# Reordering the software-pipelined attention stages on the tensor, scalar and vector engines, and unrolling the expert loops

A Trainium2 kernel in raw Bass, reviewed for correctness before it was run.

## The reference

~~~python
import numpy as np
import jax
import jax.numpy as jnp
def _softmax(x, axis=-1):
    return jax.nn.softmax(x, axis=axis)
def _gelu(x):
    return jax.nn.gelu(x, approximate=True)
def _silu(x):
    return jax.nn.silu(x)
def _sigmoid(x):
    return jax.nn.sigmoid(x)
def _layernorm(x, axis=-1, eps=1e-05):
    m = jnp.mean(x, axis=axis, keepdims=True)
    v = jnp.var(x, axis=axis, keepdims=True)
    return (x - m) / jnp.sqrt(v + eps)
def _scatter_add(tgt, idx, src, axis=0):
    return tgt.at[idx].add(src)
def _segment_sum(src, seg, n):
    return jax.ops.segment_sum(src, seg, n)
kernel_name = 'mk_macaron_d1_jaxref_r8_90a7e0'
def setup_inputs(seed: int=0):
    np.random.seed(seed)
    _w = jnp.asarray
    def _L0_attn_setup():
        import jax, jax.numpy as jnp
        import numpy as np
        N_HEAD = 16
        EPS = 1e-05
        ROPE_BASE = 10000.0
        key = jax.random.key(seed)
        ks = jax.random.split(key, 6)
        B, T, C = (2, 256, 128)
        s = 0.02
        return {'x': jax.random.normal(ks[0], (B, T, C), dtype=jnp.float32), 'wq': jax.random.normal(ks[1], (C, C), dtype=jnp.float32) * s, 'wk': jax.random.normal(ks[2], (C, C), dtype=jnp.float32) * s, 'wv': jax.random.normal(ks[3], (C, C), dtype=jnp.float32) * s, 'wproj': jax.random.normal(ks[4], (C, C), dtype=jnp.float32) * s, 'g_rms': jnp.ones((C // N_HEAD,), dtype=jnp.float32)}
    _L0_attn_in = _L0_attn_setup()
    def _L0_ffn_setup():
        import jax, jax.numpy as jnp
        import numpy as np
        D_MODEL, D_FF, N_EXP = (128, 512, 8)
        key = jax.random.key(seed)
        ks = jax.random.split(key, 8)
        s = lambda fan_in: 1.0 / np.sqrt(fan_in)
        x = jax.random.normal(ks[0], (4, 256, D_MODEL), dtype=jnp.float32)
        Wr = jax.random.uniform(ks[1], (N_EXP, D_MODEL), jnp.float32, -s(D_MODEL), s(D_MODEL))
        br = jax.random.uniform(ks[2], (N_EXP,), jnp.float32, -s(D_MODEL), s(D_MODEL))
        W1 = jax.random.uniform(ks[3], (N_EXP, D_FF, D_MODEL), jnp.float32, -s(D_MODEL), s(D_MODEL))
        b1 = jax.random.uniform(ks[4], (N_EXP, D_FF), jnp.float32, -s(D_MODEL), s(D_MODEL))
        W2 = jax.random.uniform(ks[5], (N_EXP, D_MODEL, D_FF), jnp.float32, -s(D_FF), s(D_FF))
        b2 = jax.random.uniform(ks[6], (N_EXP, D_MODEL), jnp.float32, -s(D_FF), s(D_FF))
        return {'x': x, 'Wr': Wr, 'br': br, 'W1': W1, 'b1': b1, 'W2': W2, 'b2': b2}
    _L0_ffn_in = _L0_ffn_setup()
    _d = {'L0_attn_x': _L0_attn_in['x'], 'L0_attn_wq': _L0_attn_in['wq'], 'L0_attn_wk': _L0_attn_in['wk'], 'L0_attn_wv': _L0_attn_in['wv'], 'L0_attn_wproj': _L0_attn_in['wproj'], 'L0_attn_g_rms': _L0_attn_in['g_rms'], 'L0_ffn_Wr': _L0_ffn_in['Wr'], 'L0_ffn_br': _L0_ffn_in['br'], 'L0_ffn_W1': _L0_ffn_in['W1'], 'L0_ffn_b1': _L0_ffn_in['b1'], 'L0_ffn_W2': _L0_ffn_in['W2'], 'L0_ffn_b2': _L0_ffn_in['b2']}
    _x0 = _d['L0_attn_x']
    _d['L0_attn_x'] = jax.random.normal(jax.random.fold_in(jax.random.key(seed), 1), (16, 256, 128), dtype=_x0.dtype)
    del _x0
    return _d
def reference(L0_attn_x, L0_attn_wq, L0_attn_wk, L0_attn_wv, L0_attn_wproj, L0_attn_g_rms, L0_ffn_Wr, L0_ffn_br, L0_ffn_W1, L0_ffn_b1, L0_ffn_W2, L0_ffn_b2):
    def _L0_attn_ref(x, wq, wk, wv, wproj, g_rms):
        import jax, jax.numpy as jnp
        import numpy as np
        N_HEAD = 16
        EPS = 1e-05
        ROPE_BASE = 10000.0
        B, T, C = x.shape
        H = N_HEAD
        hd = C // H
        q = (x @ wq.T).reshape(B, T, H, hd)
        k = (x @ wk.T).reshape(B, T, H, hd)
        v = (x @ wv.T).reshape(B, T, H, hd)
        def rms(t):
            var = jnp.mean(t * t, axis=-1, keepdims=True) + EPS
            return g_rms * (t * jax.lax.rsqrt(var))
        q, k = (rms(q), rms(k))
        inv_freq = 1.0 / ROPE_BASE ** (jnp.arange(0, hd, 2, dtype=jnp.float32) / hd)
        freqs = jnp.outer(jnp.arange(T, dtype=jnp.float32), inv_freq)
        cos = jnp.cos(freqs).astype(jnp.bfloat16).astype(jnp.float32)[None, :, None, :]
        sin = jnp.sin(freqs).astype(jnp.bfloat16).astype(jnp.float32)[None, :, None, :]
        def rope(u):
            d = hd // 2
            u1, u2 = (u[..., :d], u[..., d:])
            return jnp.concatenate([u1 * cos + u2 * sin, -u1 * sin + u2 * cos], axis=-1)
        q, k = (rope(q), rope(k))
        qh = q.transpose(0, 2, 1, 3)
        kh = k.transpose(0, 2, 1, 3)
        vh = v.transpose(0, 2, 1, 3)
        scale = 1.0 / jnp.sqrt(jnp.float32(hd))
        scores = jnp.einsum('bhtd,bhsd->bhts', qh, kh) * scale + 1.0
        attn = jax.nn.softmax(scores, axis=-1)
        y = jnp.einsum('bhts,bhsd->bhtd', attn, vh)
        y = y.transpose(0, 2, 1, 3).reshape(B, T, C)
        return y @ wproj.T
    def _L0_ffn_ref(x, Wr, br, W1, b1, W2, b2):
        import jax, jax.numpy as jnp
        import numpy as np
        D_MODEL, D_FF, N_EXP = (128, 512, 8)
        B, S, D = x.shape
        xf = x.reshape(-1, D)
        logits = xf @ Wr.T + br
        expert_idx = jnp.argmax(logits, axis=-1)
        h = jax.nn.relu(jnp.einsum('td,efd->etf', xf, W1) + b1[:, None, :])
        y = jnp.einsum('etf,edf->etd', h, W2) + b2[:, None, :]
        out = y[expert_idx, jnp.arange(xf.shape[0])]
        return out.reshape(B, S, D)
    x = L0_attn_x
    x = x + 0.5 * _L0_ffn_ref(_layernorm(x, axis=-1), L0_ffn_Wr, L0_ffn_br, L0_ffn_W1, L0_ffn_b1, L0_ffn_W2, L0_ffn_b2)
    x = x + _L0_attn_ref(_layernorm(x, axis=-1), L0_attn_wq, L0_attn_wk, L0_attn_wv, L0_attn_wproj, L0_attn_g_rms)
    x = x + 0.5 * _L0_ffn_ref(_layernorm(x, axis=-1), L0_ffn_Wr, L0_ffn_br, L0_ffn_W1, L0_ffn_b1, L0_ffn_W2, L0_ffn_b2)
    return x
_drawn_inputs = setup_inputs
def setup_inputs(seed=0):
    import zlib
    import numpy as np
    out = dict(_drawn_inputs(seed))
    spreads = {'L0_attn_g_rms': (1.0, 0.6)}
    factors = {'L0_attn_wq': 6.196, 'L0_attn_wk': 8.0, 'L0_attn_wv': 5.443, 'L0_attn_wproj': 5.307}
    for name, (base, spread) in spreads.items():
        noise = np.random.default_rng([zlib.crc32(name.encode()), seed]).standard_normal(out[name].shape)
        drawn = base * np.exp(spread * noise) if base else spread * noise
        out[name] = jnp.asarray(drawn.astype(out[name].dtype))
    for name, factor in factors.items():
        out[name] = (out[name] * factor).astype(out[name].dtype)
    return out
~~~

## The kernel before

This version passed the check below.

Parts that the change does not touch are left out, as marked.

~~~python
import concourse.bass as bass
from concourse import mybir
from contextlib import ExitStack
import numpy as np
P = 128
SEQ_TILES = 2
N_SEQ = 16
N_TILES = N_SEQ * SEQ_TILES
T = SEQ_TILES * P
N_HEAD = 16
HD = P // N_HEAD
N_EXP = 8
D_FF = 512
FC = D_FF // P
EPS = 1e-5
S_TILES = N_TILES + N_EXP - 1
CH = 4
N_CHUNK = N_TILES // CH
GH = 4
N_GRP = N_HEAD // GH
SPLIT = 3 * HD
def program(nc, x, wqkvT, wpT, g_rms, wrT, br, w1T, b1, w2T, b2,
            ident, before, ones, expert_rank, tile_start, rope_cos, rope_sin, out):
    F32, F32R, I32 = mybir.dt.float32, mybir.dt.float32r, mybir.dt.int32
    ALU, ACT, AX = mybir.AluOpType, mybir.ActivationFunctionType, mybir.AxisListType.X
    ds = bass.ds
    sorted_x = nc.dram_tensor("sorted_x", [S_TILES * P, P], F32).ap()
    sorted_y = nc.dram_tensor("sorted_y", [S_TILES * P, P], F32).ap()
# ... lines 29 to 33 left out
    with ctx:
        def sb(name, shape, dt=F32):
            return ctx.enter_context(nc.sbuf_tensor(name, shape, dt))
        def pb(name, shape=(P, 512), dt=F32):
            return ctx.enter_context(nc.psum_tensor(name, list(shape), dt))
        def sem(name):
            return ctx.enter_context(nc.semaphore(name))
        X = sb("X", [P, N_TILES, P])
        XN = sb("XN", [P, N_TILES, P])
# ... lines 43 to 50 left out
        I = sb("I", [P, P])
# ... lines 52 to 87 left out
        V = sb("V", [P, N_TILES, P])
# ... lines 89 to 106 left out
        PS = pb("PS", [P, 8, 512])
# ... lines 108 to 173 left out
        N_ALL = N_SEQ * N_GRP
        def after(n, first):
            return not (isinstance(n, int) and n < first)
        def attention(eng, step):
            def static(n):
                return lambda d: [(n + d, (n + d) % N_GRP, (n + d) // N_GRP)] if 0 <= n + d < N_ALL else []
            for n in range(-3, N_ALL + 4):
                step(static(n))
        N_STEP = S_TILES // 3
        @block.sync
        def _(sp):
# ... lines 185 to 195 left out
            def experts(k):
                if k == 0:
                    sp.wait_ge(pad_in, 32)
                sp.wait_ge(scattered, 16 * N_TILES * (k + 1))
                def load(t, u, wait=True):
                    if wait:
                        sp.wait_ge(xsT_ps, k * S_TILES + t - 2)
                    sp.dma_start(Xs[:, u, :], sorted_x_tiles[:, ds(t, 1), :].squeeze(1)).then_inc(xs_in[u], 16)
                def store(t, u):
                    sp.wait_ge(y_ready, k * S_TILES + t + 1)
                    sp.dma_start(sorted_y_tiles[:, ds(t, 1), :].squeeze(1), Ys[:, u, :]).then_inc(y_out[u], 16)
                for u in range(3):
                    load(u, u, wait=False)
                with sp.Fori(1, N_STEP) as i:
                    for u in range(3):
# ... lines 211 to 214 left out
            experts(0)
            def step(at):
                for m, g, b in at(2):
                    sp.wait_ge(nmaxT_ready, m + 1)
# ... lines 219 to 226 left out
        def _(pool):
            pool.dma_start(sorted_x[0:N_TILES * P, :], x).then_inc(pad_in, 16)
            pool.dma_start(sorted_x[N_TILES * P:S_TILES * P, :], x[0:(S_TILES - N_TILES) * P, :]).then_inc(pad_in, 16)
            nc.gpsimd.memset(HiLo[:, :, :, :, :, 3, :].bitcast(F32), 0.0).then_inc(const_done, 1)
            nc.gpsimd.memset(Vg[:], 0.0).then_inc(const_done, 1)
# ... lines 232 to 245 left out
            def gather(k):
                for u in range(3):
                    pool.wait_ge(y_out[u], 16 * N_STEP * (k + 1))
                for j in range(N_TILES):
                    pool.indirect_dma_start(
# ... lines 251 to 270 left out
            def split(m, g, b):
# ... lines 272 to 284 left out
                if after(m, 7):
                    pool.wait_ge(yu_ps, m - 6)
                pool.wait_ge(hi_ready, m + 1)
                for qk, lo in ((0, 1), (1, 2)):
# ... lines 289 to 291 left out
            def v_group(n, g, b):
                if isinstance(n, int) and n >= 4:
                    pool.wait_ge(yu_ps, n - 3)
                nc.gpsimd.tensor_copy(Vg[:, g, :, :, 0:HD],
                                      V[:, ds(SEQ_TILES * b, SEQ_TILES), GH * HD * g:GH * HD * (g + 1)]
                                      .rearrange("p t (h d) -> p t h d", d=HD)).then_inc(vg_ready, 1)
            def step(at):
                for m in at(3):
                    split(*m)
# ... lines 301 to 307 left out
        def _(pe):
# ... lines 309 to 317 left out
            def route(k):
                base = 2 * N_CHUNK * k
                for c in range(N_CHUNK + 1):
                    if c < N_CHUNK:
                        transpose_chunk(c, base)
                    if c >= 1:
                        pe.wait_ge(xnT_ready, base + c)
                        for u in range(CH):
                            j = CH * (c - 1) + u
                            last = nc.tensor.matmul(PS[:, 2, j * N_EXP:(j + 1) * N_EXP],
                                                    XnT[:, (c - 1) % 2, u * P:(u + 1) * P], Wr[:],
                                                    start=True, stop=True)
                        last.then_inc(logits_ps, 1)
                pe.wait_ge(totals_ready, k + 1)
                tot = Seen[:, N_TILES - 1, :]
                nc.tensor.matmul(PS[:, 3, 0:N_EXP], Before[:], tot, start=True, stop=True)
                nc.tensor.matmul(PS[:, 3, N_EXP:2 * N_EXP], Ones[:], tot, start=True, stop=True).then_inc(counts_ps, 1)
            def experts(k):
                K0 = k * S_TILES
                def x_transpose(t, u, third):
                    pe.wait_ge(xs_in[u], 16 * (k * N_STEP + 1) + 16 * third)
                    if later(t, 1):
                        pe.wait_ge(xsT_ready, K0 + t)
                    nc.tensor.transpose(PS[:, 0, 0:P], Xs[:, u, :], I[:]).then_inc(xsT_ps, 1)
                def up(t, u):
                    e = pe.value_load(ExpI[0:1, ds(t, 1)], min_val=0, max_val=N_EXP - 1)
                    pe.wait_ge(xsT_ready, K0 + t + 1)
                    if later(t, 3):
                        pe.wait_ge(h_ready, K0 + t - 2)
                    nc.tensor.matmul(PS[:, 1 + u, :], XsT[:, u, :], W1[:, ds(e * D_FF, D_FF)],
                                     start=True, stop=True).then_inc(h_ps, 1)
                def h_transpose(t, u):
                    pe.wait_ge(h_ready, K0 + t + 1)
# ... lines 351 to 356 left out
                def down(t, u):
                    e = pe.value_load(ExpI[0:1, ds(t, 1)], min_val=0, max_val=N_EXP - 1)
                    pe.wait_ge(hT_ready, K0 + t + 1)
                    if later(t, 1):
                        pe.wait_ge(y_ready, K0 + t)
                    for c in range(FC):
                        last = nc.tensor.matmul(PS[:, 7, 0:P], HsT[:, u, c * P:(c + 1) * P],
                                                W2[:, ds(e * D_FF + c * P, P)], start=(c == 0), stop=(c == FC - 1))
                    last.then_inc(y_ps, 1)
                def later(t, lag):
                    return not (isinstance(t, int) and K0 + t < lag)
                if k == 0:
                    pe.wait_ge(w_in, 16 * 9)
                pe.wait_ge(slots_ready, k + 1)
                def step(s, u, third, static):
                    if not static or 0 <= s - 1 < S_TILES:
                        up(s - 1, (u - 1) % 3)
                    if not static or 0 <= s - 3 < S_TILES:
                        down(s - 3, u)
                    if not static or 0 <= s - 2 < S_TILES:
                        h_transpose(s - 2, (u - 2) % 3)
                    if not static or s < S_TILES:
                        x_transpose(s, u, third)
                for s in range(6):
                    step(s, s % 3, s // 3, True)
                with pe.Fori(2, N_STEP) as i:
                    for u in range(3):
                        step(3 * i + u, u, i, False)
                for s in range(S_TILES, S_TILES + 3):
                    step(s, s % 3, 0, True)
            route(0)
            experts(0)
            for c in range(N_CHUNK + 1):
                if c < N_CHUNK:
                    transpose_chunk(c, N_CHUNK)
                if c >= 1:
                    pe.wait_ge(xnT_ready, N_CHUNK + c)
                    for half in range(2):
                        b = 2 * (c - 1) + half
                        if b >= 2:
                            pe.wait_ge(nrm_ready, b - 1)
                            pe.wait_ge(v_ready, b - 1)
                        for tt in range(SEQ_TILES):
                            u = SEQ_TILES * half + tt
                            last = nc.tensor.matmul(PS[:, 2 + u, 0:3 * P],
                                                    XnT[:, (c - 1) % 2, u * P:(u + 1) * P], Wqkv[:],
                                                    start=True, stop=True)
                        last.then_inc(qkv_ps, 1)
            def qk_transpose(m, g, b):
                pe.wait_ge(hilo_ready, m + 1)
                for qk in range(2):
                    if after(m, 1):
                        pe.wait_ge(smax_ready, 4 * m - 1 + qk)
                    elif qk == 0:
                        pe.wait_ge(xnT_ready, 2 * N_CHUNK)
# ... lines 412 to 414 left out
                    last.then_inc(qkT_ps, 1)
            def max_scores(m, g, b, h):
                if h == 0:
                    pe.wait_ge(qkT_ready, 2 * m + 2)
                if h >= 2:
                    pe.wait_ge(smax_ready, 4 * m + h - 1)
                rows = slice(32 * h, 32 * h + SPLIT)
                for tt in range(SEQ_TILES):
                    last = nc.tensor.matmul(PS[:, h % 2, tt * T:(tt + 1) * T], QkT[rows, g, 0, tt * P:(tt + 1) * P],
                                            QkT[rows, g, 1, :], start=True, stop=True)
                last.then_inc(smax_ps, 1)
            def max_transpose(m, g, b):
                pe.wait_ge(nmax_ready, m + 1)
                if g in (2, 3):
                    if after(m, 5):
                        pe.wait_ge(yn_ready, m - 4)
                elif g == 0:
                    if after(b, 2):
                        pe.wait_ge(ynT_ready, b - 1)
                elif after(b, 2):
                    pe.wait_ge(x_attn, b - 1)
                for tt in range(SEQ_TILES):
                    last = nc.tensor.transpose(PS[0:GH, 7, tt * P:(tt + 1) * P], Nmax[:, g, tt, :], I[:])
                last.then_inc(nmaxT_ps, 1)
            def scores(n, g, b, pair):
                if pair == 0:
                    pe.wait_ge(max_in[g], 16 * b + 16)
                if after(n, 1):
                    pe.wait_ge(exp_ready, 2 * n + pair - 1)
                for c in range(SEQ_TILES):
                    for h in (2 * pair, 2 * pair + 1):
                        rows = slice(32 * h, 32 * h + SPLIT + 1)
                        last = nc.tensor.matmul(PS[:, 2 + h, c * T:(c + 1) * T], QkT[rows, g, 1, c * P:(c + 1) * P],
                                                QkT[rows, g, 0, :], start=True, stop=True)
                last.then_inc(score_ps, 1)
            def values(n, g, b):
                pe.wait_ge(exp_ready, 2 * n + 2)
                pe.wait_ge(vg_ready, n + 1)
                if after(n, 1):
                    pe.wait_ge(yu_ready, n)
                for c in range(SEQ_TILES):
                    for h in range(GH):
                        last = nc.tensor.matmul(PS[32 * h:32 * h + 32, 6, 0:T], Vg[:, g, c, h, :],
                                                Pt[:, g % 2, h, c, :], start=(c == 0), stop=(c == SEQ_TILES - 1))
                last.then_inc(yu_ps, 1)
            def y_transpose(n, g, b):
                pe.wait_ge(yu_ready, n + 1)
                if not isinstance(n, int) or n + 4 < N_ALL:
                    pe.wait_ge(nmaxT_ready, n + 5)
# ... lines 464 to 468 left out
                    pe.wait_ge(yn_ready, n)
                for tt in range(SEQ_TILES):
                    last = nc.tensor.transpose(PS[:, 7, tt * P:(tt + 1) * P], YuT[:, g % 2, tt * P:(tt + 1) * P], I[:])
                last.then_inc(yb_ps, 1)
            def yn_transpose(b):
                pe.wait_ge(yn_ready, 4 * b + 4)
                for tt in range(SEQ_TILES):
                    last = nc.tensor.transpose(PS[:, 7, tt * P:(tt + 1) * P], Yn[:, tt, :], I[:])
                last.then_inc(ynT_ps, 1)
            def project(n, b):
                pe.wait_ge(ynT_ready, b + 1)
                if not isinstance(n, int) or n - 3 < N_SEQ * N_GRP:
                    pe.wait_ge(yn_ready, n - 2)
                for tt in range(SEQ_TILES):
                    last = nc.tensor.matmul(PS[:, 7, tt * P:(tt + 1) * P], YnT[:, tt * P:(tt + 1) * P], Wp[:],
                                            start=True, stop=True)
                last.then_inc(proj_ps, 1)
            def step(at):
                for m in at(3):
                    qk_transpose(*m)
                for n in at(0):
                    scores(*n, 0)
                    scores(*n, 1)
                for m in at(3):
                    max_scores(*m, 0)
                    max_scores(*m, 1)
                for n in at(-1):
                    values(*n)
                for m in at(3):
                    max_scores(*m, 2)
                    max_scores(*m, 3)
                for n, g, b in at(-3):
                    if g == 3:
                        yn_transpose(b)
                for n, g, b in at(-4):
                    if g == 3:
                        project(n + 4, b)
                for m in at(2):
                    max_transpose(*m)
                for n in at(-2):
                    y_transpose(*n)
            attention(pe, step)
            route(1)
            experts(1)
        @block.scalar
        def _(act):
            def copy(dst, src):
                return nc.scalar.activation(dst, src, ACT.Copy)
            def normalise_and_transpose(f):
                act.wait_ge(ln_var, f + 1)
                nc.scalar.activation(Std[:], Var[:], ACT.Sqrt).then_inc(ln_std, 1)
                for c in range(N_CHUNK):
                    n = f * N_CHUNK + c
                    act.wait_ge(xnT_ps, n + 1)
                    if c >= 2:
                        if f == 1:
                            act.wait_ge(qkv_ps, 2 * (c - 1))
                        else:
                            act.wait_ge(logits_ps, (f // 2) * N_CHUNK + c - 1)
                    copy(XnT[:, c % 2, :], PS[:, c % 2, :]).then_inc(xnT_ready, 1)
                    if f == 1:
                        for b in (2 * c - 2, 2 * c - 1):
# ... lines 531 to 539 left out
            def squares(b):
                act.wait_ge(qkv_ps, b + 1)
                if b >= 2:
                    act.wait_ge(ss_sum, b - 1)
                src = PS[:, 2 + 2 * (b % 2):4 + 2 * (b % 2), :]
                nc.scalar.activation(Sq[:, b % 2], src[:, :, 0:2 * P], ACT.Square).then_inc(sq_ready, 1)
                copy(V[:, SEQ_TILES * b:SEQ_TILES * b + SEQ_TILES, :], src[:, :, 2 * P:3 * P]).then_inc(v_ready, 1)
            def deviation(b):
                act.wait_ge(ss_ready, b + 1)
                nc.scalar.activation(Rr[:, b % 2], Ss[:, b % 2], ACT.Sqrt).then_inc(rms_std, 1)
            def experts(k):
                K0 = k * S_TILES
                def later(t, lag):
                    return not (isinstance(t, int) and K0 + t < lag)
                def x_evacuate(t, u):
                    act.wait_ge(xsT_ps, K0 + t + 1)
                    if later(t, 3):
                        act.wait_ge(h_ps, K0 + t - 2)
                    copy(XsT[:, u, :], PS[:, 0, 0:P]).then_inc(xsT_ready, 1)
                def relu(t, u):
                    act.wait_ge(hT_ps, K0 + t + 1)
                    if later(t, 3):
                        act.wait_ge(y_ps, K0 + t - 2)
                    nc.scalar.activation(HsT[:, u, :], PS[:, 4 + u, :], ACT.Relu).then_inc(hT_ready, 1)
                def step(s, u, static):
                    if not static or 0 <= s - 2 < S_TILES:
                        relu(s - 2, (u - 2) % 3)
                    if not static or s < S_TILES:
                        x_evacuate(s, u)
                for s in range(6):
                    step(s, s % 3, True)
                with act.Fori(2, N_STEP) as i:
                    for u in range(3):
                        step(3 * i + u, u, False)
                for s in range(S_TILES, S_TILES + 2):
                    step(s, s % 3, True)
            normalise_and_transpose(0)
            experts(0)
            normalise_and_transpose(1)
            def step(at):
                for m, g, b in at(3):
                    for qk in range(2):
                        act.wait_ge(qkT_ps, 2 * m + 1 + qk)
                        if qk == 0 and after(m, 4):
                            act.wait_ge(score_ps, 2 * (m - 3))
                        copy(QkT[:, g, qk, :], PS[:, qk, 0:T]).then_inc(qkT_ready, 1)
                for n, g, b in at(0):
                    for pair in range(2):
                        act.wait_ge(score_ps, 2 * n + pair + 1)
                        if pair == 0 and after(n, 2):
                            act.wait_ge(yu_ps, n - 1)
                        nc.scalar.activation(Pt[:, g % 2, 2 * pair:2 * pair + 2, :, :].rearrange("p h c t -> p (h c t)"),
                                             PS[:, 2 + 2 * pair:4 + 2 * pair, :].rearrange("p h t -> p (h t)"),
                                             ACT.Exp).then_inc(exp_ready, 1)
                for n, g, b in at(-1):
                    act.wait_ge(yu_ps, n + 1)
                    if after(n, 2):
                        act.wait_ge(yb_ps, n - 1)
                    copy(YuT[:, g % 2, :], PS[:, 6, 0:T]).then_inc(yu_ready, 1)
                for n, g, b in at(-3):
                    if g == 3:
                        act.wait_ge(ynT_ps, b + 1)
                        if after(b, 1):
                            act.wait_ge(proj_ps, b)
                        copy(YnT[:], PS[:, 7, 0:T]).then_inc(ynT_ready, 1)
                for m, g, b in at(2):
                    act.wait_ge(nmaxT_ps, m + 1)
                    nc.scalar.activation(NmaxT[:, g, :], PS[0:GH, 7, 0:T], ACT.Copy, bias=1.0).then_inc(nmaxT_ready, 1)
            attention(act, step)
            normalise_and_transpose(2)
            experts(1)
        @block.vector
        def _(dve):
            def link(ins):
                links[0] += 1
                ins.then_inc(step_done, 1)
                dve.wait_ge(step_done, links[0])
            links = [0]
            tt_, ts_ = nc.vector.tensor_tensor, nc.vector.tensor_scalar
            def layernorm(f):
                with dve.Fori(0, N_CHUNK) as c:
                    for u in range(CH):
                        last = nc.vector.bn_stats(St[:, ds(CH * c + u, 1), :].squeeze(1), X[:, ds(CH * c + u, 1), :].squeeze(1))
                    last.then_inc(stats_done, 1)
                dve.wait_ge(stats_done, N_CHUNK * (f + 1))
                tt_(Mean[:], St[:, :, 1], St[:, :, 4], ALU.add)
                tt_(Dm[:], St[:, :, 1], St[:, :, 4], ALU.subtract)
                link(tt_(Var[:], St[:, :, 2], St[:, :, 5], ALU.add))
                ts_(Mean[:], Mean[:], 0.5, None, ALU.mult)
                link(tt_(Dm[:], Dm[:], Dm[:], ALU.mult))
                link(nc.vector.scalar_tensor_tensor(out=Var[:], in0=Dm[:], scalar=P / 4.0, in1=Var[:],
                                                    op0=ALU.mult, op1=ALU.add))
                ts_(Var[:], Var[:], 1.0 / P, EPS, ALU.mult, ALU.add).then_inc(ln_var, 1)
                dve.wait_ge(ln_std, f + 1)
                link(nc.vector.reciprocal(Rstd[:], Std[:]))
                with dve.Fori(0, N_CHUNK) as c:
                    for u in range(CH):
                        j = ds(CH * c + u, 1)
                        last = ts_(XN[:, j, :].squeeze(1), X[:, j, :].squeeze(1), Mean[:, j], Rstd[:, j],
                                   ALU.subtract, ALU.mult)
                    last.then_inc(xn_ready, 1)
            def route(k):
# ... lines 642 to 645 left out
                logits = PS[:, 2, 0:N_TILES * N_EXP].rearrange("p (j e) -> p j e", e=N_EXP)
                link(tt_(Lg[:], logits, over_tiles(Br[:]), ALU.add))
                link(nc.vector.tensor_reduce(Mx[:], Lg[:], AX, ALU.max))
                link(tt_(Hot[:], Lg[:], over_experts(Mx[:]), ALU.is_ge))
                link(tt_(Lg[:], Hot[:], over_tiles(Rank[:]), ALU.mult))
                link(nc.vector.tensor_reduce(Mx[:], Lg[:], AX, ALU.max))
                link(tt_(Hot[:], over_tiles(Rank[:]), over_experts(Mx[:]), ALU.is_equal))
                for e in range(N_EXP):
                    last = nc.vector.tensor_tensor_scan(Seen[:, :, e], OneCol[:], Hot[:, :, e], 0.0, ALU.mult, ALU.add)
                last.then_inc(totals_ready, 1)
                dve.wait_ge(counts_ps, k + 1)
                link(ts_(PadI[:], PS[:, 3, N_EXP:2 * N_EXP], float(P - 1), None, ALU.add))
                shift = P.bit_length() - 1
                link(ts_(PadI[:], PadI[:], shift, shift, ALU.logical_shift_right, ALU.logical_shift_left))
                link(nc.vector.tensor_copy(Pad[:], PadI[:]))
                link(nc.vector.tensor_tensor_scan(End[:], OneCol[:, 0:N_EXP], Pad[:], 0.0, ALU.mult, ALU.add))
                link(tt_(Base[:], End[:], Pad[:], ALU.subtract))
                link(tt_(Base[:], Base[:], PS[:, 3, 0:N_EXP], ALU.add))
                link(tt_(Seen[:], Seen[:], over_tiles(Base[:]), ALU.add))
                link(tt_(Seen[:], Seen[:], Hot[:], ALU.mult))
                link(nc.vector.tensor_reduce(SlotF[:], Seen[:], AX, ALU.add))
                ts_(SlotI[:], SlotF[:], -1.0, None, ALU.add)
                shape_t = [1, S_TILES, N_EXP]
                link(tt_(ExpC[:], End[0:1, :].unsqueeze(1).to_broadcast(shape_t),
                         Start[:].unsqueeze(2).to_broadcast(shape_t), ALU.is_le))
                link(nc.vector.tensor_reduce(ExpF[:], ExpC[:], AX, ALU.add))
                ts_(ExpI[:], ExpF[:], float(N_EXP - 1), None, ALU.min).then_inc(slots_ready, 1)
            def experts(k):
                K0 = k * S_TILES
                def later(t, lag):
                    return not (isinstance(t, int) and K0 + t < lag)
                def hidden(t, u):
                    e = dve.value_load(ExpI[0:1, ds(t, 1)], min_val=0, max_val=N_EXP - 1)
                    dve.wait_ge(h_ps, K0 + t + 1)
                    if later(t, 3):
                        dve.wait_ge(hT_ps, K0 + t - 2)
                    tt_(Hs[:, u, :], PS[:, 1 + u, :], B1[:, ds(e * D_FF, D_FF)], ALU.add).then_inc(h_ready, 1)
                def output(t, u, third):
                    e = dve.value_load(ExpI[0:1, ds(t, 1)], min_val=0, max_val=N_EXP - 1)
                    dve.wait_ge(y_ps, K0 + t + 1)
                    if later(t, 3):
                        dve.wait_ge(y_out[u], 16 * (k * N_STEP) + 16 * third)
                    tt_(Ys[:, u, :], PS[:, 7, 0:P], B2[:, ds(e * P, P)], ALU.add).then_inc(y_ready, 1)
                def step(s, u, third, static):
                    if not static or 0 <= s - 1 < S_TILES:
                        hidden(s - 1, (u - 1) % 3)
                    if not static or 0 <= s - 3 < S_TILES:
                        output(s - 3, u, third)
                if k == 0:
                    dve.wait_ge(w_in, 16 * 9)
                dve.wait_ge(slots_ready, k + 1)
                for s in range(3):
                    step(s, s, 0, True)
                for u in range(3):
                    step(3 + u, u, 0, True)
                with dve.Fori(2, N_STEP) as i:
                    for u in range(3):
                        step(3 * i + u, u, i - 1, False)
                for s in range(S_TILES, S_TILES + 3):
                    step(s, s % 3, N_STEP - 1, True)
            def residual(k):
                for c in range(N_CHUNK):
                    dve.wait_ge(gathered[c], 16 * CH * (k + 1))
                    xs = X[:, CH * c:CH * (c + 1), :]
                    nc.vector.scalar_tensor_tensor(out=xs, in0=XN[:, CH * c:CH * (c + 1), :], scalar=0.5, in1=xs,
                                                   op0=ALU.mult, op1=ALU.add).then_inc(x_done, 1)
            link(nc.vector.memset(OneCol[:], 1.0))
            dve.wait_ge(x_in, 16 * 4)
            layernorm(0)
            dve.wait_ge(route_in, 16 * 7)
            route(0)
            experts(0)
            half = HD // 2
            for qk in range(2):
                scale = HD ** -0.5 if qk == 0 else 1.0
                for a, c in ((0, half), (half, 0)):
                    wide = [P, SEQ_TILES, half]
                    g_same = G8[:, a:a + half].unsqueeze(1).to_broadcast(wide)
                    g_swap = G8[:, c:c + half].unsqueeze(1).to_broadcast(wide)
                    nc.vector.scalar_tensor_tensor(out=RopeA[:, :, qk, a:a + half], in0=Cos[:, :, a:a + half],
                                                   scalar=scale, in1=g_same, op0=ALU.mult, op1=ALU.mult)
                    last = nc.vector.scalar_tensor_tensor(out=RopeB[:, :, qk, a:a + half], in0=Sin[:, :, a:a + half],
                                                          scalar=scale, in1=g_swap, op0=ALU.mult, op1=ALU.mult)
            last.then_inc(tables_ready, 1)
            dve.wait_ge(tables_ready, 1)
# ... lines 731 to 733 left out
            def sums(b, par):
                dve.wait_ge(sq_ready, b + 1)
                if not (isinstance(b, int) and b < 2):
                    dve.wait_ge(rms_std, b - 1)
                nc.vector.tensor_reduce(Ss[:, par], Sq[:, par].rearrange("p t (n d) -> p (t n) d", d=HD),
                                        AX, ALU.add).then_inc(ss_sum, 1)
                dve.wait_ge(ss_sum, b + 1)
                ts_(Ss[:, par], Ss[:, par], 1.0 / HD, EPS, ALU.mult, ALU.add).then_inc(ss_ready, 1)
            def normalise(b, par):
                dve.wait_ge(rms_std, b + 1)
                nc.vector.reciprocal(Rr[:, par], Rr[:, par]).then_inc(rms_ready, 1)
                dve.wait_ge(rms_ready, b + 1)
                if not (isinstance(b, int) and b < 2):
                    dve.wait_ge(rotB_ready, b - 1)
                for tt in range(SEQ_TILES):
                    n = 2 * N_HEAD
                    last = tt_(Nrm[:, par, tt].rearrange("p q (h d) -> p (q h) d", d=HD),
                               PS[:, 2 + 2 * par + tt, 0:2 * P].rearrange("p (n d) -> p n d", d=HD),
                               Rr[:, par, n * tt:n * tt + n].unsqueeze(2).to_broadcast([P, n, HD]), ALU.mult)
                last.then_inc(nrm_ready, 1)
            def rotate(b, par):
                dst = Qk[:, ds(SEQ_TILES * b, SEQ_TILES)].rearrange("p t q (h d) -> p (t q) h d", d=HD)
                dve.wait_ge(nrm_ready, b + 1)
                tt_(dst, Nrm[:, par].rearrange("p t q (h d) -> p (t q) h d", d=HD),
                    RopeA[:].rearrange("p t q d -> p (t q) d").unsqueeze(2).to_broadcast([P, 2 * SEQ_TILES, N_HEAD, HD]),
                    ALU.mult).then_inc(rotA_ready, 1)
                dve.wait_ge(rotA_ready, b + 1)
                dve.wait_ge(rotB_ready, b + 1)
                tt_(Qk[:, ds(SEQ_TILES * b, SEQ_TILES)], Qk[:, ds(SEQ_TILES * b, SEQ_TILES)], Rot[:, par],
                    ALU.add).then_inc(qk_ready, 1)
            def qk_step(s, par, static):
                if not static or s < N_SEQ:
                    sums(s, par)
                if not static or 0 <= s - 1 < N_SEQ:
                    normalise(s - 1, 1 - par)
                if not static or 0 <= s - 2 < N_SEQ:
                    rotate(s - 2, par)
            for s in range(2):
                qk_step(s, s, True)
            with dve.Fori(1, N_SEQ // 2) as i:
                for par in range(2):
                    qk_step(2 * i + par, par, False)
            for s in range(N_SEQ, N_SEQ + 2):
                qk_step(s, s % 2, True)
            def step(at):
                for m, g, b in at(3):
                    for h in range(GH):
                        dve.wait_ge(smax_ps, 4 * m + h + 1)
                        nc.vector.tensor_reduce(Smax[:, g, h, :], PS[:, h % 2, :].rearrange("p (t s) -> p t s", s=T),
                                                AX, ALU.max).then_inc(smax_ready, 1)
                    dve.wait_ge(smax_ready, 4 * m + 4)
                    if after(m, 4):
                        dve.wait_ge(nmaxT_ps, m - 3)
                    ts_(Nmax[:, g].rearrange("p t h -> p h t"), Smax[:, g], 1.0, -1.0, ALU.add, ALU.mult)\
                        .then_inc(nmax_ready, 1)
                for n, g, b in at(-4):
                    if g == 3:
                        dve.wait_ge(proj_ps, b + 1)
                        xs = X[:, ds(SEQ_TILES * b, SEQ_TILES), :]
                        tt_(xs, PS[:, 7, 0:T].rearrange("p (t d) -> p t d", d=P), xs, ALU.add).then_inc(x_attn, 1)
                for n, g, b in at(-2):
                    dve.wait_ge(yb_ps, n + 1)
                    yb = PS[:, 7, 0:T].rearrange("p (t h r) -> p t h r", t=SEQ_TILES, r=32)
                    nc.vector.reciprocal(Rden[:], yb[:, :, :, HD]).then_inc(rden_ready, 1)
                    dve.wait_ge(rden_ready, n + 1)
                    if g == 0 and after(b, 1):
                        dve.wait_ge(ynT_ps, b)
                    tt_(Yn[:, :, GH * HD * g:GH * HD * (g + 1)].rearrange("p t (h d) -> p t h d", d=HD),
                        yb[:, :, :, 0:HD], Rden[:].unsqueeze(3).to_broadcast([P, SEQ_TILES, GH, HD]),
                        ALU.mult).then_inc(yn_ready, 1)
            attention(dve, step)
            dve.wait_ge(x_attn, N_SEQ)
            layernorm(2)
            route(1)
            experts(1)
            residual(1)
def kernel(**inputs):
    import concourse.bacc as bacc
    from concourse.bass_utils import run_bass_kernel_spmd
    def lay(a):
        return np.ascontiguousarray(a)
    a = {n.replace("L0_attn_", "").replace("L0_ffn_", ""): np.asarray(v) for n, v in inputs.items()}
    inv_freq = (1.0 / np.float32(10000.0) ** (np.arange(0, HD, 2, dtype=np.float32) / np.float32(HD))).astype(np.float32)
    freqs = np.outer(np.arange(T, dtype=np.float32), inv_freq).astype(np.float32)
    def bf16(v):
        import ml_dtypes
        return v.astype(ml_dtypes.bfloat16).astype(np.float32).reshape(SEQ_TILES, P, HD // 2).transpose(1, 0, 2)
    cos, sin = bf16(np.cos(freqs)), bf16(np.sin(freqs))
    row = np.arange(P)
    arrays = {
# ... lines 824 to 836 left out
        "expert_rank": np.tile(N_EXP - np.arange(N_EXP, dtype=np.float32), (P, 1)),
        "tile_start": (P * np.arange(S_TILES, dtype=np.float32))[None, :],
        "rope_cos": lay(np.concatenate([cos, cos], -1)),
        "rope_sin": lay(np.concatenate([sin, -sin], -1)),
    }
    nc = bacc.Bacc("TRN2", target_bir_lowering=False, num_devices=1)
    args = [nc.dram_tensor(n, v.shape, mybir.dt.from_np(v.dtype), kind="ExternalInput").ap() for n, v in arrays.items()]
    out = nc.dram_tensor("out", (N_TILES * P, P), mybir.dt.float32, kind="ExternalOutput").ap()
# ... lines 845 to 848 left out
~~~

## The change

The change shortens the attention critical path. The tensor engine issues score matmuls first in each step and interleaves the max-score, transpose and value stages. The scalar engine splits its two exponentials around the QkT copies, and the vector engine splits its maxima around the output normalisation. The expert phase drops its dynamic loops on the tensor, scalar and vector engines in favour of fully unrolled static steps, so that loop overhead goes away. All existing semaphores and buffers are kept.

~~~diff
--- before.py
+++ after.py
@@ -376,15 +376,10 @@
                     if not static or 0 <= s - 2 < S_TILES:
                         h_transpose(s - 2, (u - 2) % 3)
                     if not static or s < S_TILES:
                         x_transpose(s, u, third)
-                for s in range(6):
+                for s in range(S_TILES + 3):
                     step(s, s % 3, s // 3, True)
-                with pe.Fori(2, N_STEP) as i:
-                    for u in range(3):
-                        step(3 * i + u, u, i, False)
-                for s in range(S_TILES, S_TILES + 3):
-                    step(s, s % 3, 0, True)
             route(0)
             experts(0)
             for c in range(N_CHUNK + 1):
                 if c < N_CHUNK:
@@ -483,31 +478,31 @@
                     last = nc.tensor.matmul(PS[:, 7, tt * P:(tt + 1) * P], YnT[:, tt * P:(tt + 1) * P], Wp[:],
                                             start=True, stop=True)
                 last.then_inc(proj_ps, 1)
             def step(at):
-                for m in at(3):
-                    qk_transpose(*m)
                 for n in at(0):
                     scores(*n, 0)
                     scores(*n, 1)
                 for m in at(3):
-                    max_scores(*m, 0)
-                    max_scores(*m, 1)
-                for n in at(-1):
-                    values(*n)
-                for m in at(3):
-                    max_scores(*m, 2)
-                    max_scores(*m, 3)
+                    qk_transpose(*m)
                 for n, g, b in at(-3):
                     if g == 3:
                         yn_transpose(b)
                 for n, g, b in at(-4):
                     if g == 3:
                         project(n + 4, b)
                 for m in at(2):
                     max_transpose(*m)
+                for n in at(-1):
+                    values(*n)
+                for m in at(3):
+                    max_scores(*m, 0)
+                    max_scores(*m, 1)
                 for n in at(-2):
                     y_transpose(*n)
+                for m in at(3):
+                    max_scores(*m, 2)
+                    max_scores(*m, 3)
             attention(pe, step)
             route(1)
             experts(1)
         @block.scalar
@@ -565,38 +560,31 @@
                     if not static or 0 <= s - 2 < S_TILES:
                         relu(s - 2, (u - 2) % 3)
                     if not static or s < S_TILES:
                         x_evacuate(s, u)
-                for s in range(6):
-                    step(s, s % 3, True)
-                with act.Fori(2, N_STEP) as i:
-                    for u in range(3):
-                        step(3 * i + u, u, False)
-                for s in range(S_TILES, S_TILES + 2):
+                for s in range(S_TILES + 2):
                     step(s, s % 3, True)
             normalise_and_transpose(0)
             experts(0)
             normalise_and_transpose(1)
             def step(at):
+                def exps(n, g, pair):
+                    act.wait_ge(score_ps, 2 * n + pair + 1)
+                    if pair == 0 and after(n, 2):
+                        act.wait_ge(yu_ps, n - 1)
+                    nc.scalar.activation(Pt[:, g % 2, 2 * pair:2 * pair + 2, :, :].rearrange("p h c t -> p (h c t)"),
+                                         PS[:, 2 + 2 * pair:4 + 2 * pair, :].rearrange("p h t -> p (h t)"),
+                                         ACT.Exp).then_inc(exp_ready, 1)
+                for n, g, b in at(0):
+                    exps(n, g, 0)
                 for m, g, b in at(3):
                     for qk in range(2):
                         act.wait_ge(qkT_ps, 2 * m + 1 + qk)
                         if qk == 0 and after(m, 4):
                             act.wait_ge(score_ps, 2 * (m - 3))
                         copy(QkT[:, g, qk, :], PS[:, qk, 0:T]).then_inc(qkT_ready, 1)
                 for n, g, b in at(0):
-                    for pair in range(2):
-                        act.wait_ge(score_ps, 2 * n + pair + 1)
-                        if pair == 0 and after(n, 2):
-                            act.wait_ge(yu_ps, n - 1)
-                        nc.scalar.activation(Pt[:, g % 2, 2 * pair:2 * pair + 2, :, :].rearrange("p h c t -> p (h c t)"),
-                                             PS[:, 2 + 2 * pair:4 + 2 * pair, :].rearrange("p h t -> p (h t)"),
-                                             ACT.Exp).then_inc(exp_ready, 1)
-                for n, g, b in at(-1):
-                    act.wait_ge(yu_ps, n + 1)
-                    if after(n, 2):
-                        act.wait_ge(yb_ps, n - 1)
-                    copy(YuT[:, g % 2, :], PS[:, 6, 0:T]).then_inc(yu_ready, 1)
+                    exps(n, g, 1)
                 for n, g, b in at(-3):
                     if g == 3:
                         act.wait_ge(ynT_ps, b + 1)
                         if after(b, 1):
@@ -604,8 +592,13 @@
                         copy(YnT[:], PS[:, 7, 0:T]).then_inc(ynT_ready, 1)
                 for m, g, b in at(2):
                     act.wait_ge(nmaxT_ps, m + 1)
                     nc.scalar.activation(NmaxT[:, g, :], PS[0:GH, 7, 0:T], ACT.Copy, bias=1.0).then_inc(nmaxT_ready, 1)
+                for n, g, b in at(-1):
+                    act.wait_ge(yu_ps, n + 1)
+                    if after(n, 2):
+                        act.wait_ge(yb_ps, n - 1)
+                    copy(YuT[:, g % 2, :], PS[:, 6, 0:T]).then_inc(yu_ready, 1)
             attention(act, step)
             normalise_and_transpose(2)
             experts(1)
         @block.vector
@@ -693,17 +686,10 @@
                         output(s - 3, u, third)
                 if k == 0:
                     dve.wait_ge(w_in, 16 * 9)
                 dve.wait_ge(slots_ready, k + 1)
-                for s in range(3):
-                    step(s, s, 0, True)
-                for u in range(3):
-                    step(3 + u, u, 0, True)
-                with dve.Fori(2, N_STEP) as i:
-                    for u in range(3):
-                        step(3 * i + u, u, i - 1, False)
-                for s in range(S_TILES, S_TILES + 3):
-                    step(s, s % 3, N_STEP - 1, True)
+                for s in range(S_TILES + 3):
+                    step(s, s % 3, max(s // 3 - 1, 0), True)
             def residual(k):
                 for c in range(N_CHUNK):
                     dve.wait_ge(gathered[c], 16 * CH * (k + 1))
                     xs = X[:, CH * c:CH * (c + 1), :]
@@ -775,23 +761,20 @@
                     qk_step(2 * i + par, par, False)
             for s in range(N_SEQ, N_SEQ + 2):
                 qk_step(s, s % 2, True)
             def step(at):
-                for m, g, b in at(3):
-                    for h in range(GH):
+                def maxima(m, g, heads):
+                    for h in heads:
                         dve.wait_ge(smax_ps, 4 * m + h + 1)
                         nc.vector.tensor_reduce(Smax[:, g, h, :], PS[:, h % 2, :].rearrange("p (t s) -> p t s", s=T),
                                                 AX, ALU.max).then_inc(smax_ready, 1)
-                    dve.wait_ge(smax_ready, 4 * m + 4)
-                    if after(m, 4):
-                        dve.wait_ge(nmaxT_ps, m - 3)
-                    ts_(Nmax[:, g].rearrange("p t h -> p h t"), Smax[:, g], 1.0, -1.0, ALU.add, ALU.mult)\
-                        .then_inc(nmax_ready, 1)
                 for n, g, b in at(-4):
                     if g == 3:
                         dve.wait_ge(proj_ps, b + 1)
-                        xs = X[:, ds(SEQ_TILES * b, SEQ_TILES), :]
+                        xs = X[:, SEQ_TILES * b:SEQ_TILES * (b + 1), :]
                         tt_(xs, PS[:, 7, 0:T].rearrange("p (t d) -> p t d", d=P), xs, ALU.add).then_inc(x_attn, 1)
+                for m, g, b in at(3):
+                    maxima(m, g, (0, 1))
                 for n, g, b in at(-2):
                     dve.wait_ge(yb_ps, n + 1)
                     yb = PS[:, 7, 0:T].rearrange("p (t h r) -> p t h r", t=SEQ_TILES, r=32)
                     nc.vector.reciprocal(Rden[:], yb[:, :, :, HD]).then_inc(rden_ready, 1)
@@ -800,8 +783,15 @@
                         dve.wait_ge(ynT_ps, b)
                     tt_(Yn[:, :, GH * HD * g:GH * HD * (g + 1)].rearrange("p t (h d) -> p t h d", d=HD),
                         yb[:, :, :, 0:HD], Rden[:].unsqueeze(3).to_broadcast([P, SEQ_TILES, GH, HD]),
                         ALU.mult).then_inc(yn_ready, 1)
+                for m, g, b in at(3):
+                    maxima(m, g, (2, 3))
+                    dve.wait_ge(smax_ready, 4 * m + 4)
+                    if after(m, 4):
+                        dve.wait_ge(nmaxT_ps, m - 3)
+                    ts_(Nmax[:, g].rearrange("p t h -> p h t"), Smax[:, g], 1.0, -1.0, ALU.add, ALU.mult)\
+                        .then_inc(nmax_ready, 1)
             attention(dve, step)
             dve.wait_ge(x_attn, N_SEQ)
             layernorm(2)
             route(1)
~~~

## The check

The check is the build for the chip, then a run in the instruction-level simulator with its race detector on. The run must end, and the outputs must be finite and agree with the reference within bounds. The ways it can end:

A. it passes
B. a data race: two accesses to the same memory (SBUF, PSUM or DRAM) that nothing orders, a PSUM bank conflict among them
C. a semaphore race: a wait that different increments can meet, or an increment or clear that is not ordered with a wait and can change what the wait sees
D. deadlock or hang: instructions wait on each other for ever, whether the build finds the cycle, the simulator stops, or the run times out
E. NaN or inf turns up in an output or on the way
F. wrong values: finite, but they differ from the reference by more than the check allows
G. a read of memory that was never written or still holds another tile's data, or an access out of bounds
H. the build refuses the kernel: no space, an operand or instruction that the hardware rules do not allow, or a check of the builder such as low-precision accumulation
I. the chip stops the program with an error

## The review, before the run

**Expert unrolling.** The counts match the old loops.
- PE and DVE run s = 0..41, and ACT runs 0..40. The guards bound t to 0..38.
- `third` on PE is s//3, at most 12 where it is used.
- On DVE, `max(s // 3 - 1, 0)` gives 0 for s = 3..5, i-1 in the middle and 12 in the tail, as before.
- More `value_load` results are created, each with a short life. This is a small build risk.

**Banks 0/1.** Safe.
- `qk_transpose(m)` waits `smax_ready` at 4m-1 and 4m, so heads 2 and 3 of m-1 have been reduced.
- `max_scores` waits `qkT_ready, 2 * m + 2`, then `smax_ready, 4 * m + h - 1`.

**Banks 2–5, Pt and QkT.** Safe.
- `scores` waits `exp_ready` 2n-1 and 2n.
- `exps` waits `yu_ps, n - 1` before reusing a Pt slot.
- The QkT copy for n+3 waits `score_ps` 2n, so `scores(n-1)` has finished with that slot.

**Bank 6 and YuT.** Safe. `values(n)` waits `yu_ready, n`, and the YuT copy waits `yb_ps, n - 1`.

**Deadlock.** None found.
- In step n, PE needs only ACT, DVE, Pool and SP work from earlier steps, or step-n work whose inputs PE has already issued.
- `max_transpose` with g==1 waits `x_attn`. DVE now does that residual before `maxima(n+3)`, which matches PE's new order.

**Bank 7, steady state.** Safe.
- `y_transpose(n-2)` waits `nmaxT_ready` n+3.
- `max_transpose(m)` waits `yn_ready, m - 4`, `ynT_ready, b - 1` or `x_attn, b - 1`. Each names the last reader of the bank.

**Bank 7, pipeline fill.** This deserves the least trust. For m = 1..4 every conditional wait in `max_transpose` is off:
- m=1: g=1, and `after(b, 2)` is false with b=0.
- m=2 and m=3: `after(m, 5)` is false.
- m=4: g=0, and `after(b, 2)` is false with b=1.

Only `pe.wait_ge(nmax_ready, m + 1)` remains, and that is a DVE increment. No `y_transpose` runs before step 2, so the previous user of bank 7 is `max_transpose(m-1)`. Its reader is ACT's `NmaxT[:, g, :]` activation over `PS[0:GH, 7, 0:T]`. PE must not overwrite the bank before that read ends.

The old order covered this indirectly. In step n, PE ran `max_scores(n+3)` before `max_transpose(n+2)`. `max_scores` waits for ACT's step-n QkT copies, which follow ACT's step n-1 and so follow NmaxT(n+1). The new order puts `max_transpose(n+2)` ahead of `max_scores(n+3)`, so that edge comes too late.

Tracing m=1:
- Step -2 on PE: `qk_transpose(1)`, `max_transpose(0)`, then `max_scores(1, ·)`, which waits `qkT_ready` 4.
- Step -2 on ACT: the QkT(1) copies bring `qkT_ready` to 4, and only then does NmaxT(0) run. The value 4 does not imply that NmaxT(0) is done.
- Step -1 on PE: `qk_transpose(2)` waits `hilo_ready` 3 and `smax_ready` 7 and 8. Then `max_transpose(1)` waits `nmax_ready` 2.
- DVE's maxima and Nmax for m=1 wait only on PE and DVE semaphores. Pool's split for m=2 waits only on Pool's own semaphores and `qkT_ps`, 2, and does not depend on the ACT read.

So nothing orders the ACT read of `PS[0:4, 7, 0:256]` before PE rewrites the same bytes. It recurs:
- m=2: `max_in[0]` proves only NmaxT(0), and NmaxT(1) is needed.
- m=3: `exp_ready` 2 precedes NmaxT(2) on ACT.
- m=4: `exp_ready` 4 precedes NmaxT(3).
- m=5 is closed, because the new DVE order puts Yn(0) before Nmax(5).

The Trainium skill's "PSUM — Partial Sum Buffer" page says that the hardware does not arbitrate between two engines on one bank and quadrant; software must guard it. In practice the read probably finishes first, so values may well be right, but a happens-before detector should flag the missing edge. A repair is to wait `nmaxT_ready, m` in `max_transpose` for 1 <= m <= 4.

**Numerics.** The arithmetic is unchanged.

Chances: A 9%, B 80%, C 2%, D 3%, E 1%, F 1%, G 1%, H 3%, I 0%.

Forecast: B

## The result

The version failed with a data race.

~~~text
PsumBankConflict: PSUM bank conflict (core 0): PE WRITE(PS) and the earlier Activation READ(PS) both use PSUM bank 7, partitions 0-31, and nothing orders them: the earlier instruction is Activation instruction #149 and engine PE is only synchronized with Activation instructions through #148. Two engines may not access one 2048-byte PSUM bank within the same 32-partition quadrant at the same time, reads included and whether or not their bytes overlap (here partitions 0-3 on Activation and 0-3 on PE): the bank is one single-ported RAM per partition and the hardware does not arbitrate. On trn2 the NEFF runs to completion and NRT reports TRAINIUM_NC_ERROR_TYPE_PSUM_COLLISION (NRT_EXEC_COMPLETED_WITH_ERR, code 1004), a colliding read can return corrupted data and a colliding Activation or DVE write is mostly dropped; measured for every pairing of a PE write, an Activation read or write and a DVE read or write in one block, clean across quadrants and across banks. Order the two with a semaphore wait, or put them on different banks. (neuron-cc's scheduler fences such pairs, in a pass concourse does not run; Tile serializes the accesses to each PSUM bank.)
Prior Instruction I-10662 : ACT Activation wait:S[nmaxT_ps]>=1 out=[dt.float32r@NmaxT_set:[[1024, 4], [1, 256]]] in=[dt.float32@PS_set+3584:[[4096, 4], [1, 256]], 1, 1, 0] func=ActivationFunctionType.Copy  update:S[nmaxT_ready]++1
Current Instruction I-4488 :  PE Matmult wait:S[nmax_ready]>=2 out=[dt.float32@PS_set+3584:[[4096, 4], [1, 128]]] in=[dt.float32@I_set:[[128, 128], [1, 128]], dt.float32@Nmax_set+8:[[32, 128], [1, 4]]] start_tensor_calc=True stop_tensor_calc=True is_transpose=True tile_size=(128, 32) tile_position=(0, 0) 
~~~

## The repair

A later version passed the same check. Against the failing version:

~~~diff
--- before.py
+++ after.py
@@ -414,25 +414,25 @@
                 if h >= 2:
                     pe.wait_ge(smax_ready, 4 * m + h - 1)
                 rows = slice(32 * h, 32 * h + SPLIT)
                 for tt in range(SEQ_TILES):
                     last = nc.tensor.matmul(PS[:, h % 2, tt * T:(tt + 1) * T], QkT[rows, g, 0, tt * P:(tt + 1) * P],
                                             QkT[rows, g, 1, :], start=True, stop=True)
                 last.then_inc(smax_ps, 1)
             def max_transpose(m, g, b):
                 pe.wait_ge(nmax_ready, m + 1)
-                if g in (2, 3):
-                    if after(m, 5):
-                        pe.wait_ge(yn_ready, m - 4)
-                elif g == 0:
-                    if after(b, 2):
-                        pe.wait_ge(ynT_ready, b - 1)
-                elif after(b, 2):
+                if 1 <= m <= N_GRP:
+                    pe.wait_ge(nmaxT_ready, m)
+                elif m > N_GRP and (g in (2, 3) or b < 2):
+                    pe.wait_ge(yn_ready, m - 4)
+                elif b >= 2 and g == 0:
+                    pe.wait_ge(ynT_ready, b - 1)
+                elif b >= 2:
                     pe.wait_ge(x_attn, b - 1)
                 for tt in range(SEQ_TILES):
                     last = nc.tensor.transpose(PS[0:GH, 7, tt * P:(tt + 1) * P], Nmax[:, g, tt, :], I[:])
                 last.then_inc(nmaxT_ps, 1)
             def scores(n, g, b, pair):
                 if pair == 0:
                     pe.wait_ge(max_in[g], 16 * b + 16)
                 if after(n, 1):
                     pe.wait_ge(exp_ready, 2 * n + pair - 1)
~~~

## Why

**What the tool reports.** The PE instruction carries `wait:S[nmax_ready]>=2`. In `max_transpose` that wait is `pe.wait_ge(nmax_ready, m + 1)`, so m = 1. Its output at PS offset 3584 = 7 × 512, 128 columns wide, is the tt = 0 half of the 256 columns used in bank 7. The Activation instruction waits `nmaxT_ps` >= 1 and reads 256 columns from the same offset, so it is the NmaxT activation for m = 0. PE is about to overwrite the transposed maxima of m = 0 and does not know that ACT has read them.

**Why no wait covers m = 1.** The test `g in (2, 3)` is false, `g == 0` is false, and `elif after(b, 2)` is false with b = 0. Only the wait on `nmax_ready` remains. DVE raises that semaphore, and the DVE work behind it (maxima and Nmax for m = 1) waits on PE semaphores for its inputs.

**What PE knows about ACT.** In step n = -2, ACT runs the two QkT copies for m = 1 and then NmaxT(0). In the same step PE runs `max_transpose(0)` and then `max_scores(1, 0)`, which waits `qkT_ready` at 2m + 2 = 4. That count is reached by the second copy, the instruction just before NmaxT(0). This fits "#149" and "through #148".

In step -1 PE runs `qk_transpose(2)`, which adds only `hilo_ready` and `smax_ready`. It then runs `max_transpose(1)`, and the conflict arises.

**Why the earlier order was clean.** `max_scores(2, 0)` used to stand before `max_transpose(1)` in step -1. It waits `qkT_ready` 6, which ACT reaches in its step -1, after NmaxT(0) in step -2. The edge was a side effect of a wait meant for QkT. The edit moved `max_transpose` above `max_scores` and lost it. ACT's own reordering plays no part at m = 1: with n below 0, only copies and NmaxT run there.

**The same gap up to m = 4, by reading.**
- m = 2 needs NmaxT(1); `max_in[0]` vouches only for NmaxT(0).
- m = 3 and m = 4 see `exp_ready` 2 and 4. Both are raised before the NmaxT they need in ACT's step.

From m = 5 on, the last reader of bank 7 is named by a wait or implied by one.

**The repair.** `if 1 <= m <= N_GRP: pe.wait_ge(nmaxT_ready, m)` removes the fault. `nmaxT_ready` is raised by the ACT read itself, so value m means that NmaxT(m-1) has finished. This is a true ordering and does not merely silence the check. It cannot close a cycle, since NmaxT(m-1) depends on PE work issued a step earlier.

The next branch, `m > N_GRP and (g in (2, 3) or b < 2)`, keeps the old waits for g = 2 and 3. It also gives m = 5 an explicit `yn_ready` 1. By reading, that was already implied, because the new DVE order puts Yn(0) before Nmax(5). The last two branches restate the old waits for b >= 2. The repair leaves the expert unrolling and the ACT and DVE reorderings alone, and the result passes.

**Not settled.** The run stopped at m = 1, so the conflicts at m = 2, 3 and 4 rest on reading. A wait at m = 1 alone was not run. Whether the two accesses would overlap in time is not shown either.

## On a chip

It can do harm. The Trainium skill's "PSUM — Partial Sum Buffer" page says that a TensorE write and a ScalarE read of one bank and quadrant at the same time end in a collision error (status 1004), mostly with wrong data for the reader. By reading the code, a PE write landing first would also destroy the transposed maxima of the earlier group before ACT copies them. Whether the timing makes the two meet on a chip is not shown.

## The review in hindsight

The review was right in letter, place and first trip. The deciding step was to list trips, m = 1 to 4, at which every conditional wait in `max_transpose` is off and an earlier read is left unguarded (the waits are off at m = 0 and m = 5 too, but m = 0 has no earlier NmaxT read and the DVE order closes m = 5). It then asked what had protected them before: "The new order puts `max_transpose(n+2)` ahead of `max_scores(n+3)`, so that edge comes too late." Counting `qkT_ready` to 4 and seeing that NmaxT(0) comes after that count matches the tool's #148 and #149. The suggested wait on `nmaxT_ready, m` for 1 <= m <= 4 is the one the repair uses.

One real flaw is the remark "In practice the read probably finishes first". No timing shown supports it. What the code settles is only that nothing orders the two accesses.

## What to carry to other kernels

When stages are reordered inside a software-pipelined step, list for each reused bank the wait that names its last reader. Where there is none, find the neighbouring wait that supplied the order by accident, and check that it still comes first. Work through the fill trips separately, because guards such as `after(m, 5)` switch the explicit waits off there, and the previous user of the bank may be a different stage from the one in steady state. A count reached by the instruction just before the reader does not show that the reader has finished; the direct wait is on the semaphore that the reader itself raises.
